# A change to a kernel

A Trainium2 kernel in Tile for eight cores. Each change is traced through the code before it is run; then its result is given, and at the end why.

## The inputs

From the reference program:

~~~python
kernel_name = 'mk_cond_seq_d1_seqx_r4_8a4a62'
~~~

The reference program's inputs, by name, type and shape, before any split over the cores:

~~~text
x: bfloat16 [16, 256, 256]
cond_1024: bfloat16 [16, 256]
L0_cond_adaln_mamba_w: bfloat16 [256, 768]
L0_cond_adaln_mamba_b: bfloat16 [768]
L0_cond_adaln_mlp_w: bfloat16 [256, 768]
L0_cond_adaln_mlp_b: bfloat16 [768]
L0_cond_mlp_w1: bfloat16 [256, 512]
L0_cond_mlp_w2: bfloat16 [256, 512]
L0_cond_mlp_w3: bfloat16 [512, 256]
L0_cond_fwd_in_w: bfloat16 [256, 1024]
L0_cond_fwd_xproj_w: bfloat16 [512, 640]
L0_cond_fwd_dt_bias: bfloat16 [512]
L0_cond_fwd_A_log: bfloat16 [512, 64]
L0_cond_fwd_D: bfloat16 [512]
L0_cond_fwd_out_w: bfloat16 [512, 256]
L0_cond_bwd_in_w: bfloat16 [256, 1024]
L0_cond_bwd_xproj_w: bfloat16 [512, 640]
L0_cond_bwd_dt_bias: bfloat16 [512]
L0_cond_bwd_A_log: bfloat16 [512, 64]
L0_cond_bwd_D: bfloat16 [512]
L0_cond_bwd_out_w: bfloat16 [512, 256]
~~~

## The kernel

This version passes the check below.

~~~python
from concourse import mybir
BF = mybir.dt.bfloat16
F32 = mybir.dt.float32
ALU = mybir.AluOpType
ACTF = mybir.ActivationFunctionType
ENG = mybir.EngineType
EPS = 1e-5
PRE = "L0_cond_"
DIRS = ("fwd", "bwd")
T = 512
L = 256
TC = 8
def input_shard_spec():
    ax = ("core_a", "core_b", "hbm")
    return {"x": (ax, None, None), "cond_1024": (ax, None)}
def kernel(tc, ins, outs):
    nc = tc.nc
    W = {k[len(PRE):]: v[:] for k, v in ins.items() if k.startswith(PRE)}
    x, cond, out = ins["x"][:], ins["cond_1024"][:], outs[0][:]
    with tc.sbuf_pool(name="const", bufs=1) as cp:
        IJ = cp.tile([128, 3, 128], BF, name="IJ")
        M16 = cp.tile([128, 16], BF, name="M16")
        maskq = cp.tile([128, 2], F32, name="maskq")
        M64 = cp.tile([128, 64], BF, name="M64")
        ones = cp.tile([1, 128], BF, name="ones")
        nc.gpsimd.memset(IJ[:], 0.0)
        def diag(ap, n, base, step):
            nc.gpsimd.affine_select(out=ap, in_=ap, pattern=[[step, n]], compare_op=ALU.not_equal, fill=1.0, base=base, channel_multiplier=1)
        diag(IJ[:, 0, :], 128, 0, -1)
        diag(IJ[:, 1, 0:64], 64, -63, 1)
        diag(IJ[:, 1, 64:128], 64, -127, 1)
        diag(IJ[:, 2, 64:128], 64, 0, -1)
        diag(IJ[:, 2, 0:64], 64, -64, -1)
        m16f = cp.tile([128, 16], F32, name="m16f")
        nc.vector.tensor_reduce(out=m16f[:], in_=IJ[:, 0, :].rearrange("p (l j) -> p j l", j=16), axis=mybir.AxisListType.X, op=ALU.add)
        nc.vector.tensor_copy(out=M16[:], in_=m16f[:])
        nc.vector.tensor_tensor(out=M64[:], in0=IJ[:, 0, 0:64], in1=IJ[:, 0, 64:128], op=ALU.add)
        nc.gpsimd.memset(maskq[:], 0.0)
        for l in range(4):
            nc.gpsimd.memset(maskq[32 * l:32 * l + 32, l % 2:l % 2 + 1], 1.0)
        nc.gpsimd.memset(ones[:], 1.0)
        mhalf = cp.tile([128, 4], F32, name="mhalf")
        nc.gpsimd.memset(mhalf[:], -0.5)
        xt = cp.tile([128, 4, 256], BF, name="xt")
        ow, dD = {}, {}
        xs, sz, dtX, Ut, Ax, dcb, yg, ysb, CT, bc = {}, {}, {}, {}, {}, {}, {}, {}, {}, {}
        for d in DIRS:
            xs[d] = cp.tile([128, 4, T], BF, name=f"xs_{d}")
            sz[d] = cp.tile([128, 4, T], BF, name=f"sz_{d}")
            dtX[d] = cp.tile([128, 8, L], BF, name=f"dtX_{d}")
            Ut[d] = cp.tile([128, 4, 512], BF, name=f"Ut_{d}")
            Ax[d] = cp.tile([128, 2, 2, 8, 64], BF, name=f"Ax_{d}")
            dcb[d] = cp.tile([128, 4, 128], BF, name=f"dcb_{d}")
            CT[d] = cp.tile([128, L], BF, name=f"CT_{d}")
            bc[d] = cp.tile([128, 4, 128], BF, name=f"bc_{d}")
            ysb[d] = cp.tile([128, 4, 512], BF, name=f"ysb_{d}")
            dD[d] = cp.tile([128, 4, 128], BF, name=f"dD_{d}")
            ow[d] = cp.tile([128, 4, 256], BF, name=f"ow_{d}")
        g1 = cp.tile([128, 256], F32, name="g1")
        g2 = cp.tile([128, 256], F32, name="g2")
        m2 = cp.tile([128, 4, 2], F32, name="m2")
        def layernorm(pool, src, name):
            st = pool.tile([128, 4, 6], F32, name=f"st_{name}")
            mv = pool.tile([128, 4, 2], F32, name=f"mv_{name}")
            rs = pool.tile([128, 4], F32, name=f"rs_{name}")
            xn = pool.tile([128, 4, 256], BF, name=f"xn_{name}")
            for k in range(4):
                nc.vector.bn_stats(out=st[:, k, :], in_=src[:, k, :])
                nc.vector.bn_aggr(out=mv[:, k, :], in_=st[:, k, :])
            nc.vector.tensor_scalar(out=rs[:], in0=mv[:, :, 1], scalar1=EPS, scalar2=None, op0=ALU.add)
            nc.gpsimd.tensor_tensor(out=rs[:], in0=rs[:], in1=mhalf[:], op=ALU.pow)
            for k in range(4):
                nc.vector.tensor_scalar(out=xn[:, k, :], in0=src[:, k, :], scalar1=mv[:, k, 0:1], scalar2=rs[:, k:k + 1], op0=ALU.subtract, op1=ALU.mult)
            return xn
        CH = [1, 2] + [4] * 11 + [TC] * 26
        CT0 = [1 + sum(CH[:c]) for c in range(len(CH))]
        CHUNK = [0] + [c for c, n in enumerate(CH) for _ in range(n)]
        GN = [min(8, 16 // n) for n in CH]
        NB = [32 // g for g in GN]
        END = [sum(NB[:c + 1]) for c in range(len(CH))]
        ORDER = [(c, f, g0, r) for c, n in enumerate(CH) for f in range(2) for g0 in range(0, 8, GN[c]) for r in range(2)]
        Bx, E, A, Y, H, TMP, Cx = {}, {}, {}, {}, {}, {}, {}
        with (
            tc.sbuf_pool(name="early", bufs=1) as ep,
            tc.psum_pool(name="psA", bufs=2) as psA,
            tc.manual_schedule(engines={ENG.PE, ENG.DVE, ENG.Activation, ENG.Pool}),
        ):
            emitted = 0
            def make_B(d, tb, h, lo, hi, eng):
                if lo == 0:
                    Bx[d, tb, h] = ep.tile([128, 32, 64], BF, name=f"Bx_{d}", bufs=2)
                n = hi - lo
                eng.tensor_tensor(out=Bx[d, tb, h][:, lo:hi], in0=bc[d][:, tb, 0:64].unsqueeze(1).to_broadcast([128, n, 64]), in1=M64[:, 32 * h + lo:32 * h + hi].unsqueeze(2).to_broadcast([128, n, 64]), op=ALU.mult)
            def put_C(d, tb, h):
                view = Cx[d, h][:].rearrange("p (t s) -> p t s", s=65)[:, :, 32 * h]
                t0 = tb * 64 + h * 32
                nc.gpsimd.tensor_copy(out=view, in_=CT[d][:, t0:t0 + 32])
            def make_E(d, c, eng):
                e = E[d, c] = ep.tile([128, 8, TC, 16], BF, name=f"E_{d}", bufs=2)
                n, t0 = CH[c], CT0[c]
                eng.tensor_tensor(out=e[:, :, 0:n], in0=dtX[d][:, :, t0:t0 + n].unsqueeze(3).to_broadcast([128, 8, n, 16]), in1=M16[:].unsqueeze(1).unsqueeze(1).to_broadcast([128, 8, n, 16]), op=ALU.mult)
            def bank():
                nonlocal emitted
                if emitted >= len(ORDER):
                    return
                c, f, g0, r = ORDER[emitted]
                emitted += 1
                d, n = DIRS[f], CH[c]
                G = GN[c]
                if g0 == 0 and r == 0:
                    A[d, c] = ep.tile([128, TC, 512], BF, name=f"A_{d}", bufs=3)
                ag = psA.tile([128, 512], F32, name="arg")
                R = slice(r * 64, r * 64 + 64)
                for g in range(G):
                    for q in range(2):
                        for b in range(2):
                            o = ag[b * 64:b * 64 + 64, g * 32 * n:(g + 1) * 32 * n].rearrange("p (t q e) -> p q t e", q=2, e=16)[:, q]
                            nc.tensor.matmul(o, lhsT=Ax[d][R, b, q, g0 + g, :], rhs=E[d, c][R, g0 + g, 0:n, :], start=True, stop=True)
                o = A[d, c][:, 0:n].rearrange("p t (g r e) -> p g t r e", g=8, r=2)[:, g0:g0 + G, :, r, :]
                nc.scalar.activation(out=o, in_=ag[:, 0:G * n * 32].rearrange("p (g t e) -> p g t e", g=G, t=n), func=ACTF.Exp, scale=-1.0)
                if g0 + G == 8 and r == 1 and c + 2 < len(CH):
                    make_E(d, c + 2, nc.gpsimd)
            cb = {}
            adw, inx, inz, xpw, alog, dtb, Dk, adT, adr, hT, dtbf = {}, {}, {}, {}, {}, {}, {}, {}, {}, {}, {}
            for s in ("mamba", "mlp"):
                adw[s] = ep.tile([128, 2, 768], BF, name=f"adw_{s}")
                adT[s] = ep.tile([128, 4], BF, name=f"adT_{s}")
                adr[s] = ep.tile([1, 256], BF, name=f"adr_{s}")
            for d in DIRS:
                inz[d] = ep.tile([128, 2, 512], BF, name=f"inz_{d}")
                xpw[d] = ep.tile([128, 4, 640], BF, name=f"xpw_{d}")
                hT[d] = ep.tile([128, 2, 4, 2, 64], BF, name=f"hT_{d}")
                cb[d] = ep.tile([128, 4], F32, name=f"cb_{d}")
                Dk[d] = ep.tile([128, 4], BF, name=f"Dk_{d}")
            cT = ep.tile([128, 2, 2], BF, name="cT")
            cB = ep.tile([128, 2, 2, 64], BF, name="cB")
            S = ep.tile([128, 2, 2, 128], BF, name="S")
            u, dt = sz, ysb
            def modvec(ps, s, m):
                for c in range(4):
                    o = ps[:, 2 * c:2 * c + 2]
                    for k in range(2):
                        nc.tensor.matmul(o, lhsT=adw[s][:, k, c * 128:(c + 1) * 128], rhs=cT[:, k, :], start=(k == 0), stop=(k == 1))
                pv = ps[:, 0:8].rearrange("p (c b) -> p c b", c=4)
                nc.vector.tensor_tensor(out=m[:], in0=pv, in1=adT[s][:].unsqueeze(2).to_broadcast([128, 4, 2]), op=ALU.add)
                nc.vector.tensor_scalar(out=m[:, 2:4, :], in0=m[:, 2:4, :], scalar1=1.0, scalar2=None, op0=ALU.add)
            def gate(s, g):
                ps = psA.tile([128, 512], F32, name="arg")
                for k in range(2):
                    nc.tensor.matmul(ps[:, :256], lhsT=cB[:, k].rearrange("p b i -> p (b i)"), rhs=adw[s][:, k, 512:768], start=(k == 0), stop=False)
                nc.tensor.matmul(ps[:, :256], lhsT=ones[:], rhs=adr[s][:], start=False, stop=True)
                nc.scalar.activation(out=g[:], in_=ps[:, :256], func=ACTF.Copy)
            def zproj(d, m):
                ps = psA.tile([128, 512], F32, name="arg")
                for k in range(2):
                    nc.tensor.matmul(ps[:], lhsT=inz[d][:, k, m * 128:(m + 1) * 128], rhs=hT[d][:, k].rearrange("p a b t -> p (a b t)"), start=(k == 0), stop=(k == 1))
                nc.scalar.activation(out=sz[d][:, m, :], in_=ps[:], func=ACTF.Silu)
            def permute_rest(d, dg):
                ps = psA.tile([128, 512], F32, name="arg")
                tok = dt[d][:, dg, :].rearrange("p (k b i) -> p k b i", k=4, b=2)
                for jj in range(2):
                    for b in range(2):
                        nc.tensor.matmul(ps[:, jj * 192:(jj + 1) * 192], lhsT=S[:, jj, b, :], rhs=tok[:, 1:4, 1 - b, :], start=(b == 0), stop=(b == 1))
                nc.scalar.activation(out=dtX[d][:, 2 * dg:2 * dg + 2, 64:256], in_=ps[:, 0:384].rearrange("p (g t) -> p g t", g=2), func=ACTF.Copy)
            def c_state(ps, d, lo, hi):
                n = (hi - lo) * 64
                for b in range(2):
                    for k in range(4):
                        nc.tensor.matmul(ps[b * 64:(b + 1) * 64, 0:n], lhsT=xpw[d][:, k, 576:640], rhs=xs[d][:, k, :].rearrange("p (k b i) -> p k b i", k=4, b=2)[:, lo:hi, 1 - b, :], start=(k == 0), stop=(k == 3))
                return CT[d][:, lo * 64:hi * 64], ps[:, 0:n]
            def c_rest(d):
                o, i_ = c_state(psA.tile([128, 512], F32, name="arg"), d, 1, 4)
                nc.scalar.activation(out=o, in_=i_, func=ACTF.Copy)
            def u_tok(ps, d, tb):
                for m in range(4):
                    nc.tensor.matmul(ps[:, m * 128:(m + 1) * 128], lhsT=u[d][:, m, tb * 128:(tb + 1) * 128], rhs=IJ[:, 0, :], start=True, stop=True)
            def u_rest(d, tb):
                ps = psA.tile([128, 512], F32, name="arg")
                u_tok(ps, d, tb)
                nc.scalar.activation(out=Ut[d][:, tb, :], in_=ps[:], func=ACTF.Copy)
            with (
                tc.sbuf_pool(name="pre", bufs=1) as pp,
                tc.psum_pool(name="psP", bufs=6) as ps0,
            ):
                def misc():
                    return ps0.tile([128, 512], F32, name="misc")
                def load(eng, dst, src):
                    eng.dma_start(out=dst, in_=src)
                def kp(w):
                    return w.rearrange("(k p) n -> p k n", p=128)
                c2 = pp.tile([2, 256], BF, name="c2")
                for d in DIRS:
                    inx[d] = pp.tile([128, 2, 512], BF, name=f"inx_{d}")
                    alog[d] = pp.tile([128, 4, 64], BF, name=f"alog_{d}")
                    dtb[d] = pp.tile([128, 4], BF, name=f"dtb_{d}")
                load(nc.scalar, c2[:], cond)
                load(nc.sync, xt[0:64], x[1].rearrange("(k p) d -> p k d", p=64))
                load(nc.scalar, xt[64:128], x[0].rearrange("(k p) d -> p k d", p=64))
                load(nc.sync, adw["mamba"][:], kp(W["adaln_mamba_w"]))
                load(nc.scalar, adT["mamba"][:], W["adaln_mamba_b"][0:512].rearrange("(k p) -> p k", p=128))
                for d in DIRS:
                    load(nc.sync, alog[d][:], kp(W[f"{d}_A_log"]))
                for d in DIRS:
                    load(nc.sync, inx[d][:], kp(W[f"{d}_in_w"][:, 0:512]))
                for d in DIRS:
                    load(nc.scalar, dtb[d][:], W[f"{d}_dt_bias"].rearrange("(k p) -> p k", p=128))
                for d in DIRS:
                    load(nc.sync, xpw[d][:], kp(W[f"{d}_xproj_w"]))
                for d in DIRS:
                    load(nc.sync, inz[d][:], kp(W[f"{d}_in_w"][:, 512:1024]))
                load(nc.sync, adw["mlp"][:], kp(W["adaln_mlp_w"]))
                for s in ("mamba", "mlp"):
                    load(nc.sync, adr[s][:], W[f"adaln_{s}_b"][512:768].unsqueeze(0))
                load(nc.sync, adT["mlp"][:], W["adaln_mlp_b"][0:512].rearrange("(k p) -> p k", p=128))
                for d in DIRS:
                    load(nc.sync, Dk[d][:], W[f"{d}_D"].rearrange("(k p) -> p k", p=128))
                for d in DIRS:
                    load(nc.sync, ow[d][:], kp(W[f"{d}_out_w"]))
                wz = ysb["fwd"][:, 0, :]
                nc.vector.memset(wz, 0.0)
                def warm(n, cols=512):
                    ps = misc()
                    for _ in range(n):
                        nc.tensor.matmul(ps[:, 0:cols], lhsT=wz[:, 0:128], rhs=wz[:, 0:cols], start=True, stop=True)
                warm(8)
                st = pp.tile([128, 4, 6], F32, name="st")
                mv = pp.tile([128, 4, 2], F32, name="mv")
                rs = pp.tile([128, 4], F32, name="rs")
                xn = pp.tile([128, 4, 256], BF, name="xn")
                nc.gpsimd.memset(S[:], 0.0)
                for jj in range(2):
                    for b in range(2):
                        nc.gpsimd.tensor_copy(out=S[:, jj, b, :].rearrange("p (q c e) -> p q c e", q=4, c=2)[:, :, b, :], in_=IJ[:, 0, jj * 64:jj * 64 + 64].rearrange("p (q e) -> p q e", q=4))
                ps = misc()
                for k in range(2):
                    nc.tensor.matmul(ps[:, 2 * k:2 * k + 2], lhsT=c2[:, k * 128:(k + 1) * 128], rhs=IJ[0:2, 2, 64:66], start=True, stop=True)
                for bp in range(2):
                    nc.vector.tensor_copy(out=cT[:, :, bp], in_=ps[:, 0:4].rearrange("p (k b) -> p k b", k=2)[:, :, 1 - bp])
                for k in range(4):
                    nc.vector.bn_stats(out=st[:, k, :], in_=xt[:, k, :])
                    nc.vector.bn_aggr(out=mv[:, k, :], in_=st[:, k, :])
                nc.vector.tensor_scalar(out=rs[:], in0=mv[:, :, 1], scalar1=EPS, scalar2=None, op0=ALU.add)
                nc.gpsimd.tensor_tensor(out=rs[:], in0=rs[:], in1=mhalf[:], op=ALU.pow)
                m1 = pp.tile([128, 4, 2], F32, name="m1")
                modvec(misc(), "mamba", m1)
                for k in range(4):
                    nc.vector.tensor_scalar(out=xn[:, k, :], in0=xt[:, k, :], scalar1=mv[:, k, 0:1], scalar2=rs[:, k:k + 1], op0=ALU.subtract, op1=ALU.mult)
                Ae = {d: pp.tile([128, 4, 64], BF, name=f"Ae_{d}") for d in DIRS}
                for d in DIRS:
                    nc.scalar.activation(out=Ae[d][:], in_=alog[d][:], func=ACTF.Exp)
                nc.scalar.preload_act_table(ACTF.Silu)
                def spread_A(d):
                    for b in range(2):
                        ps = misc()
                        for jj in range(2):
                            nc.tensor.matmul(ps[:, jj * 256:(jj + 1) * 256], lhsT=S[:, jj, b, :], rhs=Ae[d][:].rearrange("p g s -> p (g s)"), start=True, stop=True)
                        for q in range(2):
                            o = Ax[d][:, b, q].rearrange("p (g j) s -> p j g s", j=2)
                            i_ = ps[:].rearrange("p (j g s) -> p j g s", j=2, g=4)
                            if q == 0:
                                nc.scalar.activation(out=o, in_=i_, func=ACTF.Copy, scale=maskq[:, 0:1])
                            else:
                                nc.vector.tensor_scalar(out=o, in0=i_, scalar1=maskq[:, 1:2], scalar2=None, op0=ALU.mult)
                for d in DIRS:
                    spread_A(d)
                warm(4)
                for f, d in enumerate(DIRS):
                    for dm in range(2):
                        ps = misc()
                        for tb in range(4):
                            o = (tb, 3 - tb)[f]
                            nc.tensor.matmul(ps[:, o * 128:(o + 1) * 128], lhsT=xn[:, tb, dm * 128:(dm + 1) * 128], rhs=IJ[:, f, :], start=True, stop=True)
                        for bp in range(2):
                            o = hT[d][:, dm, :, bp, :]
                            i_ = ps[:].rearrange("p (k b i) -> p k b i", k=4, b=2)[:, :, bp, :]
                            if bp == 0:
                                nc.vector.tensor_scalar(out=o, in0=i_, scalar1=m1[:, 2 + dm, bp:bp + 1], scalar2=m1[:, dm, bp:bp + 1], op0=ALU.mult, op1=ALU.add)
                            else:
                                nc.scalar.activation(out=o, in_=i_, func=ACTF.Identity, scale=m1[:, 2 + dm, bp:bp + 1], bias=m1[:, dm, bp:bp + 1])
                warm(3)
                for d in DIRS:
                    for m in range(4):
                        ps = misc()
                        for k in range(2):
                            nc.tensor.matmul(ps[:], lhsT=inx[d][:, k, m * 128:(m + 1) * 128], rhs=hT[d][:, k].rearrange("p a b t -> p (a b t)"), start=(k == 0), stop=(k == 1))
                        nc.scalar.activation(out=xs[d][:, m, :], in_=ps[:], func=ACTF.Silu)
                for d in DIRS:
                    dtbf[d] = pp.tile([128, 4], F32, name=f"dtbf_{d}")
                    nc.vector.tensor_copy(out=dtbf[d][:], in_=dtb[d][:])
                for d in DIRS:
                    for h in range(2):
                        Cx[d, h] = ep.tile([128, 32 * 65], BF, name=f"Cx_{d}{h}")
                        nc.gpsimd.memset(Cx[d, h][:], 0.0)
                def xproj(d, o, m, lo, hi):
                    for k in range(4):
                        nc.tensor.matmul(o, lhsT=xpw[d][:, k, m * 128:(m + 1) * 128], rhs=xs[d][:, k, lo:hi], start=(k == 0), stop=(k == 3))
                def soft(d, m, lo, hi, i_):
                    nc.scalar.activation(out=dt[d][:, m, lo:hi], in_=i_, func=ACTF.Softplus, bias=dtbf[d][:, m:m + 1])
                def bc_tok(d, lo, hi):
                    ps = misc()
                    for tb in range(lo, hi):
                        for k in range(4):
                            nc.tensor.matmul(ps[:, tb * 128:(tb + 1) * 128], lhsT=xs[d][:, k, tb * 128:(tb + 1) * 128], rhs=xpw[d][:, k, 512:640], start=(k == 0), stop=(k == 3))
                    nc.vector.tensor_copy(out=bc[d][:, lo:hi].rearrange("p a b -> p (a b)"), in_=ps[:, lo * 128:hi * 128])
                def permute0(d):
                    ps = misc()
                    for g in range(8):
                        tok = dt[d][:, g // 2, 0:128].rearrange("p (b i) -> p b i", b=2)
                        for b in range(2):
                            nc.tensor.matmul(ps[:, g * 64:(g + 1) * 64], lhsT=S[:, g % 2, b, :], rhs=tok[:, 1 - b, :], start=(b == 0), stop=(b == 1))
                    nc.vector.tensor_copy(out=dtX[d][:, :, 0:64], in_=ps[:].rearrange("p (g t) -> p g t", g=8))
                for d in DIRS:
                    ps = misc()
                    for m in range(4):
                        xproj(d, ps[:, m * 128:(m + 1) * 128], m, 0, 128)
                    for m in range(4):
                        soft(d, m, 0, 128, ps[:, m * 128:(m + 1) * 128])
                    nc.vector.tensor_tensor(out=u[d][:, :, 0:128], in0=dt[d][:, :, 0:128], in1=xs[d][:, :, 0:128], op=ALU.mult)
                for d in DIRS:
                    for m in range(4):
                        ps = misc()
                        xproj(d, ps[:, 0:384], m, 128, 512)
                        soft(d, m, 128, 512, ps[:, 0:384])
                    permute0(d)
                    make_E(d, 0, nc.vector)
                    bc_tok(d, 0, 1)
                    make_B(d, 0, 0, 0, 8, nc.vector)
                    ps = misc()
                    u_tok(ps, d, 0)
                    nc.vector.tensor_copy(out=Ut[d][:, 0, :], in_=ps[:])
                for d in DIRS:
                    make_E(d, 1, nc.vector)
                for d in DIRS:
                    o, i_ = c_state(misc(), d, 0, 1)
                    nc.vector.tensor_copy(out=o, in_=i_)
                for d in DIRS:
                    bc_tok(d, 1, 4)
                    prod = pp.tile([128, 4, 64], F32, name=f"prod_{d}")
                    nc.vector.tensor_tensor(out=prod[:], in0=bc[d][:, :, 0:64], in1=bc[d][:, :, 64:128], op=ALU.mult)
                    nc.vector.tensor_reduce(out=cb[d][:], in_=prod[:], axis=mybir.AxisListType.X, op=ALU.add)
                for _ in range(END[0]):
                    bank()
                for d in DIRS:
                    put_C(d, 0, 0)
                for _ in range(NB[1]):
                    bank()
                for d in DIRS:
                    make_B(d, 0, 0, 8, 32, nc.gpsimd)
                for d in DIRS:
                    nc.vector.tensor_tensor(out=u[d][:, :, 128:512], in0=dt[d][:, :, 128:512], in1=xs[d][:, :, 128:512], op=ALU.mult)
            with (
                tc.sbuf_pool(name="scan", bufs=1, reuse_waits="tile") as sp,
                tc.psum_pool(name="psS", bufs=2, reuse_waits="tile") as ps1,
            ):
                def outer(d, t):
                    H[d, t] = ps1.tile([128, 512], F32, name=f"H_{d}")
                    tb, tt = divmod(t, 64)
                    h, i = divmod(tt, 32)
                    for b in range(2):
                        q = slice((1 - b) * 64, (1 - b) * 64 + 64)
                        nc.tensor.matmul(H[d, t][b * 64:b * 64 + 64, :], lhsT=Bx[d, tb, h][q, i, :], rhs=Ut[d][q, tb, :], start=True, stop=(t == 0))
                def cterm(t, b):
                    tb, tt = divmod(t, 64)
                    h, i = divmod(tt, 32)
                    q = slice(b * 64, b * 64 + 64)
                    for f, d in enumerate(DIRS):
                        p = b ^ f
                        if (d, tb) not in Y:
                            Y[d, tb] = ps1.tile([128, 512], F32, name=f"Y_{d}", bufs=1)
                        nc.tensor.matmul(Y[d, tb][p * 64:p * 64 + 64, :], lhsT=Cx[d, h][q, i * 64:(i + 1) * 64], rhs=TMP[d, t][q, :], start=(t == 1 or tt == 0), stop=(tt == 63))
                    if b == 1:
                        return
                    if tt == 63:
                        for d in DIRS:
                            nc.scalar.activation(out=ysb[d][:, tb, :], in_=Y[d, tb][:], func=ACTF.Copy)
                    if tt % 32 == 31 and tb + 1 < 4:
                        for d in DIRS:
                            make_B(d, tb + 1, h, 0, 32, nc.gpsimd)
                            put_C(d, tb + 1, h)
                LEAD = 4
                for t in (1, 0):
                    for d in DIRS:
                        outer(d, t)
                pend = [(t, b) for t in range(1, L) for b in (1, 0)]
                hold = 0
                pe = act = 0.0
                boost = False
                def can_c(t):
                    return hold == 0 and pend and pend[0][0] < t
                def next_c():
                    nonlocal hold, pe, act
                    ct, b = pend.pop(0)
                    cterm(ct, b)
                    pe += 0.132
                    if ct % 64 == 63 and b == 0:
                        hold = 3
                        act += 0.956
                def can_a(t):
                    return emitted < len(ORDER) and ORDER[emitted][0] <= CHUNK[t - 1] + 2
                def next_a():
                    nonlocal pe, act
                    bank()
                    pe += 0.132
                    act += 0.478
                def unit(t, f, goal):
                    nonlocal hold, pe, act, boost
                    n = 2 * t + f
                    pe = max(0.0, pe - 0.602) + 0.263
                    act = max(0.0, act - 0.602)
                    hold = max(0, hold - 1)
                    def lag():
                        return n - 2 * pend[0][0] - 3 + pend[0][1] if can_c(t) else -1
                    def put(nC, nA):
                        for _ in range(nC):
                            if can_c(t):
                                next_c()
                        for _ in range(nA):
                            if can_a(t):
                                next_a()
                    while lag() >= 10:
                        next_c()
                    if emitted == len(ORDER):
                        put(1 + (lag() >= 2 and pe < 0.35), 0)
                        if ends and pe < 0.5:
                            fn, args = ends.pop(0)
                            fn(*args)
                            pe += 0.53
                        return
                    if jobs and jobs[0][0] <= t and act < 0.3 and pe < 0.4 and hold == 0 and lag() < 5:
                        _, cost, fn, args = jobs.pop(0)
                        fn(*args)
                        pe += cost
                        act += 0.45
                        return
                    late = goal + LEAD - emitted
                    if not can_c(t):
                        put(0, 0 if act > 0.6 else 1 + (late > 0 and act < 0.2))
                        return
                    match = ORDER[emitted][3] != pend[0][1]
                    calm = act < 0.2 and pe < 0.35
                    if boost:
                        boost = False
                        put(1, 2)
                    elif lag() >= 1 and late > 0 and calm and match:
                        put(2, 2)
                    elif lag() >= 2 and late <= 0 and pe < 0.35:
                        put(2, 0)
                    elif late > 0 and match and calm:
                        boost = True
                        put(1, 2)
                    elif match:
                        put(1, 1)
                    else:
                        put(1, 2 if late > 0 and act < 0.3 else 0)
                def late_pool():
                    for d in DIRS:
                        put_C(d, 0, 1)
                        make_B(d, 0, 1, 0, 32, nc.gpsimd)
                def late_misc():
                    nc.gpsimd.tensor_copy(out=cB[:], in_=cT[:].unsqueeze(3).to_broadcast([128, 2, 2, 64]))
                    for d in DIRS:
                        nc.gpsimd.tensor_tensor(out=dcb[d][:], in0=IJ[:, 0:1, :].to_broadcast([128, 4, 128]), in1=cb[d][:].unsqueeze(2).to_broadcast([128, 4, 128]), op=ALU.mult)
                        nc.gpsimd.tensor_tensor(out=dD[d][:], in0=IJ[:, 0:1, :].to_broadcast([128, 4, 128]), in1=Dk[d][:].unsqueeze(2).to_broadcast([128, 4, 128]), op=ALU.mult)
                def modvec2():
                    modvec(psA.tile([128, 512], F32, name="arg"), "mlp", m2)
                jobs = [(6 + 3 * (4 * f + m), 0.4, permute_rest, (d, m)) for f, d in enumerate(DIRS) for m in range(4)]
                jobs += [(30, 0.4, c_rest, (d,)) for d in DIRS]
                jobs += [(40 + 6 * tb, 0.27, u_rest, (d, tb)) for tb in range(1, 4) for d in DIRS]
                ends = [(modvec2, ()), (gate, ("mamba", g1)), (gate, ("mlp", g2))] + [(zproj, (d, m)) for d in DIRS for m in range(4)]
                for t in range(1, L):
                    if t == 14:
                        late_pool()
                    if t == 100:
                        late_misc()
                    while emitted < END[CHUNK[t]]:
                        bank()
                    for f, d in enumerate(DIRS):
                        tmp = TMP[d, t] = sp.tile([128, 512], BF, name=f"tmp_{d}", bufs=8)
                        c = CHUNK[t]
                        i = t - CT0[c]
                        nc.vector.tensor_tensor(out=tmp[:], in0=H[d, t - 1][:], in1=A[d, c][:, i, :], op=ALU.mult)
                        if t + 1 < L:
                            if t + 2 < L:
                                outer(d, t + 1)
                            for b in range(2):
                                q = slice(b * 64, b * 64 + 64)
                                nc.tensor.matmul(H[d, t][q, :], lhsT=IJ[q, 0, b * 64:b * 64 + 64], rhs=tmp[q, :], start=False, stop=True)
                        goal = END[c] + (NB[c + 1] * (2 * i + f + 1) // (2 * CH[c]) if c + 1 < len(CH) else 0)
                        unit(t, f, goal)
                while pend:
                    next_c()
                for fn, args in ends:
                    fn(*args)
        with (
            tc.sbuf_pool(name="tail", bufs=1, reuse_waits="tile") as tp,
            tc.psum_pool(name="psT", bufs=6, reuse_waits="tile") as ps2,
        ):
            def tmisc():
                return ps2.tile([128, 512], F32, name="tmisc")
            w1 = tp.tile([128, 2, 512], BF, name="w1")
            w2 = tp.tile([128, 2, 512], BF, name="w2")
            w3 = tp.tile([128, 4, 256], BF, name="w3")
            nc.sync.dma_start(out=w1[:], in_=W["mlp_w1"].rearrange("(k p) n -> p k n", p=128))
            nc.sync.dma_start(out=w2[:], in_=W["mlp_w2"].rearrange("(k p) n -> p k n", p=128))
            nc.sync.dma_start(out=w3[:], in_=W["mlp_w3"].rearrange("(k p) n -> p k n", p=128))
            for f, d in enumerate(DIRS):
                yg[d] = tp.tile([128, 4, T], BF, name=f"yg_{d}")
                for tb in range(4):
                    ps = tmisc()
                    for dg in range(4):
                        o = ps[:, dg * 128:(dg + 1) * 128]
                        nc.tensor.matmul(o, lhsT=ysb[d][:, tb, dg * 128:(dg + 1) * 128], rhs=IJ[:, (2, 0)[f], :], start=True, stop=False)
                        nc.tensor.matmul(o, lhsT=Ut[d][:, tb, dg * 128:(dg + 1) * 128], rhs=dcb[d][:, tb, :], start=False, stop=False)
                        nc.tensor.matmul(o, lhsT=dD[d][:, dg, :], rhs=xs[d][:, dg, tb * 128:(tb + 1) * 128], start=False, stop=True)
                    s = slice(tb * 128, (tb + 1) * 128)
                    nc.vector.tensor_tensor(out=yg[d][:, :, s], in0=ps[:].rearrange("p (g t) -> p g t", g=4), in1=sz[d][:, :, s], op=ALU.mult)
            ob = tp.tile([128, 4, 256], BF, name="ob")
            for k in range(4):
                ps = tmisc()
                for dg in range(4):
                    nc.tensor.matmul(ps[:, :256], lhsT=yg["bwd"][:, dg, k * 128:(k + 1) * 128], rhs=ow["bwd"][:, dg, :], start=(dg == 0), stop=(dg == 3))
                nc.vector.tensor_copy(out=ob[:, k, :], in_=ps[:, :256])
            x1 = tp.tile([128, 4, 256], F32, name="x1")
            for k in range(4):
                ps = tmisc()
                nc.tensor.matmul(ps[:, :256], lhsT=IJ[:, 1, :], rhs=ob[:, 3 - k, :], start=True, stop=False)
                for dg in range(4):
                    nc.tensor.matmul(ps[:, :256], lhsT=yg["fwd"][:, dg, k * 128:(k + 1) * 128], rhs=ow["fwd"][:, dg, :], start=False, stop=(dg == 3))
                nc.vector.tensor_tensor(out=x1[:, k, :], in0=ps[:, :256], in1=g1[:], op=ALU.mult)
                nc.vector.tensor_tensor(out=x1[:, k, :], in0=x1[:, k, :], in1=xt[:, k, :], op=ALU.add)
            xn2 = layernorm(tp, x1, "ln2")
            h2T = tp.tile([128, 2, 4, 128], BF, name="h2T")
            for dm in range(2):
                ps = tmisc()
                for tb in range(4):
                    nc.tensor.matmul(ps[:, tb * 128:(tb + 1) * 128], lhsT=xn2[:, tb, dm * 128:(dm + 1) * 128], rhs=IJ[:, 0, :], start=True, stop=True)
                for bp in range(2):
                    s = slice(bp * 64, bp * 64 + 64)
                    nc.vector.tensor_scalar(out=h2T[:, dm, :, s], in0=ps[:].rearrange("p (k t) -> p k t", k=4)[:, :, s], scalar1=m2[:, 2 + dm, bp:bp + 1], scalar2=m2[:, dm, bp:bp + 1], op0=ALU.mult, op1=ALU.add)
            gT = tp.tile([128, 4, T], BF, name="gT")
            for m in range(4):
                p1 = tmisc()
                for k in range(2):
                    nc.tensor.matmul(p1[:], lhsT=w1[:, k, m * 128:(m + 1) * 128], rhs=h2T[:, k].rearrange("p a b -> p (a b)"), start=(k == 0), stop=(k == 1))
                sg1 = tp.tile([128, T], BF, name="sg1", bufs=2)
                nc.scalar.activation(out=sg1[:], in_=p1[:], func=ACTF.Silu)
                p2 = tmisc()
                for k in range(2):
                    nc.tensor.matmul(p2[:], lhsT=w2[:, k, m * 128:(m + 1) * 128], rhs=h2T[:, k].rearrange("p a b -> p (a b)"), start=(k == 0), stop=(k == 1))
                nc.vector.tensor_tensor(out=gT[:, m, :], in0=p2[:], in1=sg1[:], op=ALU.mult)
            fin = tp.tile([128, 4, 256], BF, name="fin")
            for k in range(4):
                ps = tmisc()
                for m in range(4):
                    nc.tensor.matmul(ps[:, :256], lhsT=gT[:, m, k * 128:(k + 1) * 128], rhs=w3[:, m, :], start=(m == 0), stop=(m == 3))
                ft = tp.tile([128, 256], F32, name="ft", bufs=2)
                nc.vector.tensor_tensor(out=ft[:], in0=ps[:, :256], in1=g2[:], op=ALU.mult)
                nc.vector.tensor_tensor(out=fin[:, k, :], in0=ft[:], in1=x1[:, k, :], op=ALU.add)
            every = tp.tile([128, 8, 1024], BF, name="every")
            with tc.collective(replica_groups=[list(range(8))], shared_outs=[every[:]], sems=1) as cc:
                (recv,) = cc.sems
                cc.remote_dma_broadcast_einops(every[:], fin[:].rearrange("p k d -> p (k d)"), remote_sem=recv, repeat="R p f -> S p R f")
                cc.wait_inc(recv, 16, acquire=[every[:]])
            for r in range(8):
                for bp in range(2):
                    eng = (nc.sync, nc.scalar)[(r + bp) % 2]
                    eng.dma_start(out=out[2 * r + 1 - bp].rearrange("(k p) d -> p k d", p=64), in_=every[bp * 64:bp * 64 + 64, r, :].rearrange("p (k d) -> p k d", k=4))
~~~

## The check

Each version is built for the chip and then run in the instruction-level simulator with its race detector on. The run must end, and the outputs must be finite and agree with the reference within bounds. A version can fail by a data race, a semaphore race, a deadlock, NaN or inf, wrong values, a read of memory that it has not written, or a refusal by the build. The simulator fills memory that was never written with NaN and refuses most reads of bytes that still belong to an earlier tile. Tile gives a tile its slot at its first write; tiles of one tag take their slots in the order in which the code first writes them, while other ready work may be reordered; a deadlock over slots is found when the kernel is built.

## Change 1, to the kernel above

~~~diff
--- before.py
+++ after.py
@@ -72,7 +72,7 @@
             for k in range(4):
                 nc.vector.tensor_scalar(out=xn[:, k, :], in0=src[:, k, :], scalar1=mv[:, k, 0:1], scalar2=rs[:, k:k + 1], op0=ALU.subtract, op1=ALU.mult)
             return xn
-        CH = [1, 2] + [4] * 11 + [TC] * 26
+        CH = [1, 2, 4] + [TC] * 31
         CT0 = [1 + sum(CH[:c]) for c in range(len(CH))]
         CHUNK = [0] + [c for c, n in enumerate(CH) for _ in range(n)]
         GN = [min(8, 16 // n) for n in CH]
~~~

### Trace

1. There is one hunk: `CH = [1, 2, 4] + [TC] * 31`. It changes chunk sizes and, through them, `CT0`, `CHUNK`, `GN`, `NB`, `END`, `ORDER`. Tags touched: `E_{d}` (2 slots), `A_{d}` (3), `arg` PSUM (2). The pacing in `unit` changes, and with it when `jobs` are issued. No tile shape changes.

2. Do the chunks cover t=1..255? 1+2+4+248 = 255, as before (1+2+44+208). `CT0` is 1, 2, 4, 8, 16, ..., 248. The last E reads `dtX[..., 248:256]`, inside L=256. `CHUNK[255]` is 33 and `A[d,33]` is indexed 0..7. In bounds.

3. Bank shapes: n=1,2 give G=8, n=4 gives G=4, n=8 gives G=2. G·n·32 is 256, 512, 512, 512 fp32 columns, one bank at most. NB = 4, 4, 8, 16; ORDER has 32/G entries per chunk, which agrees. END = 4, 8, 16, 32, 48, ..., 512.

4. Slots. Does A for chunk c+3 get issued before the last read of chunk c? `can_a` allows chunk `CHUNK[t-1] + 2`, whose slot held `CHUNK[t-1] - 1`. That chunk's DVE reads precede in program order. At t=3 chunk 3 is allowed, replacing chunk 0, read at t=1. Forced banks use only `CHUNK[t]`. E for c+2 is made after the last matmul on E[d,c]. No cycle.

5. Could an E read dtX beyond column 64 before `permute_rest`? Chunk 10 starts at 64, and its E is made with chunk 8's last bank of each direction (emitted=104 for fwd, 112 for bwd). `can_a` holds that until CHUNK[t-1]=6, so t≥33; formerly t≥41. The eight `permute_rest` jobs are eligible from t=6 to 27 but gated by `act < 0.3 and pe < 0.4`, so their issue must be traced.

6. Let n=2t+f and k be popped C halves. Then lag = n-4-k, and match means emitted and k have equal parity. Start: emitted=8, k=0.
n=2: two banks (10). n=3: 11. n=4: k=1, 13. n=5..8: one each, k=5, 17. n=9: boost, k=6, 19. n=10: k=7, 21. n=11..14: k=11, 25.
At n=15 act is 0.300 in decimals, a rounding tie, so both branches matter.

7. Branch without the job at n=15: k=12, emitted=26; at t=8 the forced loop raises emitted to 32. n=16: act 0.176, pe 0.263, job 1 runs. n=17: `put(2, 2)`, k=14, 34. Job 2 runs at n=20 (pe 0.363, act 0.13), job 3 at n=25, job 4 at n=31. At t=16 one forced bank reaches 48. Job 5 runs at n=38, 6 at n=43, 7 at n=48 (pe 0.395), 8 at n=54, t=27. All precede t=33, which closes step 5 for this branch.

8. Next: `put_C(d, 1, 0)` reads CT columns 64..95, written by `c_rest`, when `cterm(31, 0)` is popped, i.e. k=61. `can_c` requires k<2t-2, so t≥32. At n=59, k=56 and emitted=78. n=60: pe 0.295, act 0, first `c_rest`. n=61: pe 0.356, act 0, lag 1, second `c_rest`. Both come before k=61.

9. Branch with the job at n=15: emitted is forced from 25 to 32; n=16 takes `put(1, 2)`, k=12, 34; job 2 runs at n=19, job 3 at n=24, one unit earlier than before. The same rough rhythm follows, with lag one higher at times, so the later deadlines have the same or more slack. This branch was not carried to n=64, leaving a small residue of doubt.

10. `u_rest` for tb=1 is eligible at t=46 and needed by `outer(d, 64)` at t=63: about 34 units for two jobs, with a job opening every few units. tb=2 and 3 have more room. From t=8 the goal is n+17, one bank per unit.

11. TMP has 8 slots. Does DVE ever outrun C terms by 8? `while lag() >= 10` pops, and `hold` suspends for two further units at most, giving lag about 11, so the oldest pending step is about t-6. TMP[t+1] reuses t-7. Closed, independently of CH. Bx and Cx refills hang on `cterm` at tt%32==31, also independent.

12. Values: every A entry is still `Exp` of -A·dt for its own t; the grouping alone differs. `ysb` holding dt is overwritten at `cterm(63, 0)`, after the last `permute_rest` at t=27.

13. Forecast: a pass. The riskiest access is `put_C(d, 1, 0)` on CT after `c_rest`, closed by `can_c` (t≥32) against both `c_rest` jobs at t=30; next is `make_E` for chunk 10 against `permute_rest`. A missed job would show as a read of unwritten bytes.

Verdict before the run: it passes the check (chance of passing: 86 in 100).

### Result

The version read memory that it had not written, or went out of bounds.

~~~text
concourse.bass_interp.WorkerFailure: Worker process crashed during simulation: 1 (exit code 1), 2 (exit code 1), 3 (exit code 1), 4 (exit code 1), 5 (exit code 1), 6 (exit code 1), 7 (exit code 1), 8 (exit code 1)
Worker 1 raised RuntimeError: Attempt to read data for sbuf tensor CT_fwd_137 (id: 20) accessed memory that's uninitialized
(The other workers' errors are in this exception's `raised`, and on stderr.)
~~~

## Trying a fix

The message: `CT_fwd` is read before it is written. `put_C("fwd", 1, 0)` reads CT columns 64 to 95, which only `c_rest` writes. Step 9's uncarried branch, job 1 at n=15, accounts for it. Recounted, it reaches n=59 with k=55, emitted=77, pe 0.327, act 0.106 and late 3, so `boost` fires. At n=60 boosted banks again come before jobs that are due only if act is below 0.3. From n=60 to 65 act is 0.460, 0.814, 0.690, 0.566, 0.442, 0.318. `cterm(31, 0)`, k=61, pops at n=65 without `c_rest`. The new `CH` line set off this rhythm. A repair needs a deadline for the jobs; forcing overdue ones in the t loop also covers `permute_rest` and `u_rest`, which only pacing protects too.

~~~diff
--- before.py
+++ after.py
@@ -473,4 +473,7 @@
                     if t == 100:
                         late_misc()
+                    while jobs and jobs[0][0] < t:
+                        _, cost, fn, args = jobs.pop(0)
+                        fn(*args)
                     while emitted < END[CHUNK[t]]:
                         bank()
~~~

Both `c_rest` jobs are now issued by the start of t=31, while `cterm(31, 0)` needs t of at least 32. The last `permute_rest` is out by t=28, before chunk 10's E at t≥33, and the first `u_rest` pair by t=47, before t=63. A forced job takes an `arg` slot in program order, as a forced bank does, so no cycle arises. The remaining risk is a different pacing later on, which the C lag bound still limits. Chance of passing: 90 in 100.

The patched version passed the check.

The run confirms that the forced jobs remove the unwritten read in the simulator; the patched version was not run on a chip. It cures the fault: `c_rest` now precedes the pop of `cterm(31, 0)` whatever the rounding. A forced job skips `pe += cost` and `act += 0.45`, so the pacing model undercounts it, and it may be issued where the gates would have held it. A check before `put_C` in `cterm` was another place to mend.

## Why change 1 failed

The rule is in `unit`: a job's first entry is only the earliest t, and the gates on `act` and `pe` can hold it longer. Build order is program order here, so a reader's call must follow its writer's call. Before the change only the chunk pacing kept that order.

The tie at n=15 decides the branch. In double precision, the 17 additions of 0.478 and 13 subtractions of 0.602 end 11 steps of 2^-54 below the stored 0.3, so the first job runs there. A chip would likely be harmed: old SBUF bytes would enter Cx (not run).

The trace in hindsight. Step 9 went wrong. It followed the second side of the n=15 tie only to n=24, then asserted that "the later deadlines have the same or more slack". Carried on, that side meets `calm` and `match` with lag 0 at n=59, and the boost comes one unit before `c_rest` falls due. On the side of step 7 pe is 0.37 at n=59, no boost fires, and `c_rest` issues at n=60.

Step 13 then closed the read with "`can_c` (t≥32) against both `c_rest` jobs at t=30", where 30 is eligibility and not issue. The trace did pick the right access as the riskiest and recorded the unfinished branch, but forecast a pass over it. The recount agrees with steps 6, 7 and 8 on their own branch. The patched version sets the deadline that step 13 assumed.

To carry over. When a change shifts the course of a build-time pacing model that decides when a producer is issued, treat a job's due time as eligibility only, and carry every rounding branch through to the first consumer.
